# DeepFM forward pass: gathered embeddings, three-layer MLP, factorization-machine score

A Trainium2 kernel in raw Bass, and a series of changes to it. Each change is traced through the code, then its result is given.

The batch of 1024 is processed as eight tiles of 128 rows; the pool engine gathers 26 embedding rows per sample into `emb[p]`, while the sync queue streams 18 weight chunks through four slots of `raw`. The scalar and vector engines split the fp32 operands of the three layers into a rounded high part and a low remainder, and the PE sums three products (high by high, high by low, low by high) in PSUM. Tile t's first layer on the PE is interleaved with layers two and three and the FM products of tile t - 1; transposed inputs alternate between `xT[0]` and `xT[1]`, and `Z` serves in turn as the layer-two bank and as the bank for layer three and FM. The vector engine also sums the embedding pairs and forms the score. Counting semaphores such as `x_turned`, `x_hi_ready`, `x_lo_ready`, `w_lo_ready`, `l2_done` and `z_free` order the engines.

## The inputs

The reference program's inputs, by name, type and shape:

~~~text
r_x_num: float32 [1024, 13]
r_x_cat: int32 [1024, 26]
L0_rec_bias: float32 [1]
L0_rec_w_num: float32 [13, 1]
L0_rec_lin_cat: float32 [26, 12500, 1]
L0_rec_v_num: float32 [13, 64]
L0_rec_v_cat: float32 [26, 12500, 64]
L0_rec_W1: float32 [1677, 1024]
L0_rec_b1: float32 [1024]
L0_rec_W2: float32 [1024, 512]
L0_rec_b2: float32 [512]
L0_rec_W3: float32 [512, 256]
L0_rec_b3: float32 [256]
L0_rec_Wo: float32 [256, 1]
L0_rec_bo: float32 [1]
~~~

## The kernel

This version passes the check below.

~~~python
from contextlib import ExitStack
import concourse.bass as bass
from concourse import mybir
F32 = mybir.dt.float32
F32R = mybir.dt.float32r
I32 = mybir.dt.int32
ALU = mybir.AluOpType
ACT = mybir.ActivationFunctionType
AX_X = mybir.AxisListType.X
P = 128
BATCH = 1024
TILES = BATCH // P
FIELDS = 26
VOCAB = 12500
K = 64
ROW = K + 1
PAIR = 2 * ROW
N_NUM = 13
H1, H2, H3 = 1024, 512, 256
BANK = 512
HALVES = H1 // BANK
KB = FIELDS // 2
GROUPS = (KB + 1) // 2
BLOCKS = [list(range(2 * g, min(2 * g + 2, KB))) for g in range(GROUPS)]
EARLY = 8
PART = 32
NUM_K = 3 * PART
C_FM = H1
FM_COLS = ROW + 1
NUM_COLS = C_FM + FM_COLS
Z_FM = H3
Z_SQ = Z_FM + FM_COLS
RAW_SLOTS = 4
W2_CHUNK = H1 // H2
W2_CHUNKS = (H1 // P) // W2_CHUNK
CHUNKS = KB + W2_CHUNKS + 1
IN_FLIGHT = 2
SPLIT_BEFORE = [3, 5, 8, 10, 12, 14, 15, 16, 17, 18]
LATE_TURNS = (3, 4)
GATHERED = 16
def deepfm(nc, table, x_cat, x_num, w_num, W1, W2, W3, vectors, out):
    with ExitStack() as ctx:
        def sb(name, shape, dt=F32):
            return ctx.enter_context(nc.sbuf_tensor(name, shape, dt))
        def sem(name):
            return ctx.enter_context(nc.semaphore(name))
        raw = sb("raw", [P, RAW_SLOTS * H1])
        w1_hi = sb("w1_hi", [P, KB, H1], F32R)
        w1_lo = sb("w1_lo", [P, KB, H1], F32R)
        w2_hi = sb("w2_hi", [P, H1 // P, H2], F32R)
        w2_lo = sb("w2_lo", [P, H1 // P, H2], F32R)
        w3_hi = sb("w3_hi", [P, H2 // P, H3], F32R)
        w3_lo = sb("w3_lo", [P, H2 // P, H3], F32R)
        wnum = sb("wnum", [NUM_K, NUM_COLS], F32R)
        vectors_all = sb("vectors_all", [P, H2 + 2 * H3])
        b2, b3, wo = (vectors_all[:, a:b] for a, b in ((0, H2), (H2, H2 + H3), (H2 + H3, H2 + 2 * H3)))
        vnum_sq = sb("vnum_sq", [PART, 1])
        ident = sb("ident", [P, P])
        cat = sb("cat", [P, TILES * FIELDS], I32)
        wrap = sb("wrap", [P, TILES * FIELDS], I32)
        first_row = sb("first_row", [P, TILES * FIELDS], I32)
        rows = [sb(f"rows{p}", [P, FIELDS], I32) for p in range(2)]
        emb = [sb(f"emb{p}", [P, FIELDS * ROW]) for p in range(2)]
        xnum = [sb(f"xnum{p}", [NUM_K, P]) for p in range(2)]
        xnum_r = [sb(f"xnum_r{p}", [NUM_K, P], F32R) for p in range(2)]
        xnum_sq = [sb(f"xnum_sq{p}", [PART, P]) for p in range(2)]
        x_hi = [sb(f"x_hi{s}", [P, 2 * P], F32R) for s in range(2)]
        x_lo = [sb(f"x_lo{s}", [P, 2 * P], F32R) for s in range(2)]
        h = sb("h", [P, H1 + H2])
        h1, h2 = h[:, 0:H1], h[:, H1:]
        hT_hi = [sb(f"hT_hi{s}", [P, BANK], F32R) for s in range(2)]
        hT_lo = [sb(f"hT_lo{s}", [P, BANK], F32R) for s in range(2)]
        pair_sum = sb("pair_sum", [P, PAIR])
        pair_rest = sb("pair_rest", [P, PAIR])
        emb_sum = sb("emb_sum", [P, ROW])
        emb_sq = sb("emb_sq", [P, 1])
        total = sb("total", [P, ROW])
        score = sb("score", [P, 4])
        y = sb("y", [P, TILES])
        wnum_raw = emb[1][0:NUM_K, 0:NUM_COLS]
        sq_out = raw[:, 0:KB * P]
        deep_in = raw[:, 2 * H1:2 * H1 + H3]
        deep_out = raw[:, 2 * H1 + H3:2 * H1 + 2 * H3]
        ssq_out = raw[:, 3 * H1:3 * H1 + K]
        acc = [[ctx.enter_context(nc.psum_tensor(f"acc{p}{h}", [P, BANK], F32)) for h in range(HALVES)]
               for p in range(2)]
        xT = [ctx.enter_context(nc.psum_tensor(f"xT{s}", [P, BANK], F32)) for s in range(2)]
        hT = ctx.enter_context(nc.psum_tensor("hT", [P, BANK], F32))
        Z = ctx.enter_context(nc.psum_tensor("Z", [P, BANK], F32))
        cat_loaded = sem("cat_loaded")
        wnum_loaded = sem("wnum_loaded")
        vectors_loaded = sem("vectors_loaded")
        chunk_loaded = [sem(f"chunk_loaded{s}") for s in range(RAW_SLOTS)]
        xnum_loaded = [sem(f"xnum_loaded{p}") for p in range(2)]
        gathered = [[sem(f"gathered{p}{g}") for g in range(GROUPS)] for p in range(2)]
        gather_open = sem("gather_open")
        stored = sem("stored")
        first_row_ready = sem("first_row_ready")
        ident_zero = sem("ident_zero")
        ident_ready = sem("ident_ready")
        rows_step = sem("rows_step")
        rows_ready = sem("rows_ready")
        wnum_round = sem("wnum_round")
        wnum_ready = sem("wnum_ready")
        vnum_sq_ready = sem("vnum_sq_ready")
        w_hi_ready = sem("w_hi_ready")
        w_lo_ready = sem("w_lo_ready")
        xnum_round = sem("xnum_round")
        xnum_ready = sem("xnum_ready")
        x_turned = sem("x_turned")
        x_hi_ready = sem("x_hi_ready")
        x_lo_ready = sem("x_lo_ready")
        x_used = sem("x_used")
        acc_done = [sem(f"acc_done{h}") for h in range(HALVES)]
        h1_taken = [sem(f"h1_taken{h}") for h in range(HALVES)]
        h_turned = sem("h_turned")
        h_hi_ready = sem("h_hi_ready")
        h_lo_ready = sem("h_lo_ready")
        l2_done = sem("l2_done")
        h2_taken = sem("h2_taken")
        l3_done = sem("l3_done")
        fm_done = sem("fm_done")
        z_free = sem("z_free")
        pairs_summed = sem("pairs_summed")
        sum_done = sem("sum_done")
        sq_done = sem("sq_done")
        squares_ready = sem("squares_ready")
        deep_done = sem("deep_done")
        total_ready = sem("total_ready")
        ssq_ready = sem("ssq_ready")
        inter_ready = sem("inter_ready")
        y_ready = sem("y_ready")
        def slot(p, g):
            return (p * GROUPS + g) % 2
        def group_no(t, g):
            return t * GROUPS + g
        def pairs(p, k0, k1):
            return emb[p][:, :].rearrange("b (k e) -> b k e", e=PAIR)[:, k0:k1, :]
        def chunk_slot(j):
            return j % RAW_SLOTS
        def chunk_raw(j):
            return raw[:, chunk_slot(j) * H1:(chunk_slot(j) + 1) * H1]
        def chunk_split(j):
            if j < KB:
                return w1_hi[:, j, :], w1_lo[:, j, :]
            if j < KB + W2_CHUNKS:
                b = (j - KB) * W2_CHUNK
                return [w[:, b:b + W2_CHUNK, :].rearrange("p b n -> p (b n)") for w in (w2_hi, w2_lo)]
            return [w[:, :, :].rearrange("p b n -> p (b n)") for w in (w3_hi, w3_lo)]
        def chunks_before(n):
            return range(SPLIT_BEFORE[n - 1] if n else 0, SPLIT_BEFORE[n]) if n < len(SPLIT_BEFORE) else []
        block = ctx.enter_context(nc.Block())
        @block.sync
        def _(sp):
            sp.dma_start(cat[:, :], x_cat).then_inc(cat_loaded, 16)
            def load_xnum(t, p):
                sp.dma_start(xnum[p][:, :], x_num[:, bass.ds(t * P, P)]).then_inc(xnum_loaded[p], 16)
            def load_chunk(j):
                if j >= IN_FLIGHT:
                    sp.wait_ge(chunk_loaded[chunk_slot(j - IN_FLIGHT)], 16 * ((j - IN_FLIGHT) // RAW_SLOTS + 1))
                if j >= RAW_SLOTS:
                    sp.wait_ge(w_lo_ready, j - RAW_SLOTS + 1)
                if j < KB:
                    src = W1[j * P:(j + 1) * P, :]
                    dst = chunk_raw(j)
                elif j < KB + W2_CHUNKS:
                    b = (j - KB) * W2_CHUNK
                    src = W2.rearrange("(b p) n -> p b n", p=P)[:, b:b + W2_CHUNK, :]
                    dst = chunk_raw(j).rearrange("p (b n) -> p b n", n=H2)
                else:
                    src = W3.rearrange("(b p) n -> p b n", p=P)
                    dst = chunk_raw(j).rearrange("p (b n) -> p b n", n=H3)
                sp.dma_start(dst, src).then_inc(chunk_loaded[chunk_slot(j)], 16)
            sp.dma_start(wnum_raw, w_num).then_inc(wnum_loaded, 16)
            load_xnum(0, 0)
            for j in range(RAW_SLOTS):
                load_chunk(j)
            load_xnum(1, 1)
            for j in range(RAW_SLOTS, CHUNKS):
                load_chunk(j)
            sp.dma_start(vectors_all[:, :], vectors.to_broadcast((P, H2 + 2 * H3))).then_inc(vectors_loaded, 16)
            with sp.Fori(0, (TILES - 2) // 2) as i:
                for p in range(2):
                    sp.wait_ge(xnum_ready, 2 * i + p + 1)
                    load_xnum(2 * i + p + 2, p)
            sp.wait_ge(y_ready, TILES)
            sp.dma_start(out, y[:, :]).then_inc(stored, 16)
            sp.wait_ge(stored, 16)
        @block.gpsimd
        def _(pool):
            pool.iota(first_row[:, :].rearrange("p (t f) -> p t f", f=FIELDS),
                      pattern=[[0, TILES], [VOCAB, FIELDS]], base=0, channel_multiplier=0).then_inc(first_row_ready, 1)
            pool.memset(ident[:, :], 0.0).then_inc(ident_zero, 1)
            pool.wait_ge(ident_zero, 1)
            pool.affine_select(out=ident[:, :], in_=ident[:, :], compare_op=ALU.not_equal, fill=1.0, base=0,
                               pattern=[[-1, P]], channel_multiplier=1).then_inc(ident_ready, 1)
            def gather(t, p):
                pool.wait_ge(rows_ready, t + 1)
                pool.sem_inc(gather_open, 1)
                for f in range(FIELDS):
                    pool.indirect_dma_start(
                        emb[p][:, f * ROW:(f + 1) * ROW], None, table,
                        bass.IndirectOffsetOnAxis(ap=rows[p][:, f:f + 1], axis=0),
                    ).then_inc(gathered[p][f // 4], GATHERED)
            gather(0, 0)
            pool.wait_ge(wnum_ready, 1)
            pool.wait_ge(vnum_sq_ready, 1)
            gather(1, 1)
            with pool.Fori(0, (TILES - 2) // 2) as i:
                for p in range(2):
                    pool.wait_ge(x_turned, group_no(2 * i + p + 1, 0))
                    pool.wait_ge(sum_done, 2 * i + p + 1)
                    pool.wait_ge(sq_done, 2 * i + p + 1)
                    gather(2 * i + p + 2, p)
        @block.tensor
        def _(pe):
            def turn_x(t, p, g, use):
                pe.wait_ge(gathered[p][g], 2 * len(BLOCKS[g]) * GATHERED * use)
                for n, k in enumerate(BLOCKS[g]):
                    mm = pe.transpose(xT[slot(p, g)][:, n * P:(n + 1) * P], pairs(p, k, k + 1)[:, 0, 1:1 + P],
                                      ident[:, :])
                mm.then_inc(x_turned, 1)
            def layer1_num(t, p, h):
                pe.wait_ge(xnum_ready, t + 1)
                pe.matmul(acc[p][h][:, :], xnum_r[p][:, :], wnum[:, h * BANK:(h + 1) * BANK],
                          start=True, stop=False)
            def layer1(t, p, g, split_waits=False, between=None, late=False):
                s, last = slot(p, g), g == GROUPS - 1
                pe.wait_ge(x_hi_ready, group_no(t, g) + 1)
                for h in range(HALVES):
                    cols = slice(h * BANK, (h + 1) * BANK)
                    for n, k in enumerate(BLOCKS[g]):
                        if split_waits and h == 0:
                            pe.wait_ge(w_lo_ready, k + 1)
                        xh = x_hi[s][:, n * P:(n + 1) * P]
                        pe.matmul(acc[p][h][:, :], xh, w1_hi[:, k, cols], start=False, stop=False)
                        pe.matmul(acc[p][h][:, :], xh, w1_lo[:, k, cols], start=False, stop=False)
                    if h == 0:
                        pe.wait_ge(x_lo_ready, group_no(t, g) + 1)
                    elif between and late:
                        between()
                    for n, k in enumerate(BLOCKS[g]):
                        mm = pe.matmul(acc[p][h][:, :], x_lo[s][:, n * P:(n + 1) * P], w1_hi[:, k, cols],
                                       start=False, stop=last and k == BLOCKS[g][-1])
                    if last:
                        mm.then_inc(acc_done[h], 1)
                    if h == 0 and between and not late:
                        between()
                if not last:
                    mm.then_inc(x_used, 1)
            def turn_h1(t, half, bank):
                pe.wait_ge(h1_taken[half], t + 1)
                for n in range(BANK // P):
                    mm = pe.transpose(bank[:, n * P:(n + 1) * P], h1[:, half * BANK + n * P:half * BANK + (n + 1) * P],
                                      ident[:, :])
                mm.then_inc(h_turned, 1)
            def layer2(t, ks, bank, c0=0, c1=H2, between=None):
                for k in ks:
                    half, n = divmod(k, BANK // P)
                    if k % W2_CHUNK == 0 or k == ks[0]:
                        pe.wait_ge(w_lo_ready, KB + k // W2_CHUNK + 1)
                    if n == 0 or k == ks[0]:
                        pe.wait_ge(h_hi_ready, 3 * t + half + 1)
                    hh = hT_hi[half][:, n * P:(n + 1) * P]
                    pe.matmul(bank[:, 0:c1 - c0], hh, w2_hi[:, k, c0:c1], start=(k == 0), stop=False)
                    pe.matmul(bank[:, 0:c1 - c0], hh, w2_lo[:, k, c0:c1], start=False, stop=False)
                if between:
                    between()
                for k in ks:
                    half, n = divmod(k, BANK // P)
                    if n == 0 or k == ks[0]:
                        pe.wait_ge(h_lo_ready, 3 * t + half + 1)
                    mm = pe.matmul(bank[:, 0:c1 - c0], hT_lo[half][:, n * P:(n + 1) * P], w2_hi[:, k, c0:c1],
                                   start=False, stop=(k == H1 // P - 1))
                if ks[-1] == H1 // P - 1:
                    mm.then_inc(l2_done, 1)
            def turn_h2(taken, bank, c0=0, c1=H2):
                pe.wait_ge(h2_taken, taken)
                for n in range((c1 - c0) // P):
                    mm = pe.transpose(bank[:, n * P:(n + 1) * P], h2[:, c0 + n * P:c0 + (n + 1) * P], ident[:, :])
                mm.then_inc(h_turned, 1)
            def fm_numeric(t, p, bank):
                pe.matmul(bank[:, Z_FM:Z_FM + FM_COLS], xnum_r[p][:, :], wnum[:, C_FM:C_FM + FM_COLS],
                          start=True, stop=True)
                pe.matmul(bank[:, Z_SQ:Z_SQ + 1], xnum_sq[p][:, :], vnum_sq[:, :], start=True,
                          stop=True).then_inc(fm_done, 1)
            def layer3(split, ks, hi, lo, bank, between=None):
                pe.wait_ge(h_hi_ready, split)
                for n, k in enumerate(ks):
                    pe.matmul(bank[:, 0:H3], hi[:, n * P:(n + 1) * P], w3_hi[:, k, :], start=(k == 0), stop=False)
                    pe.matmul(bank[:, 0:H3], hi[:, n * P:(n + 1) * P], w3_lo[:, k, :], start=False, stop=False)
                if between:
                    between()
                pe.wait_ge(h_lo_ready, split)
                for n, k in enumerate(ks):
                    mm = pe.matmul(bank[:, 0:H3], lo[:, n * P:(n + 1) * P], w3_hi[:, k, :], start=False,
                                   stop=(k == H2 // P - 1))
                if ks[-1] == H2 // P - 1:
                    mm.then_inc(l3_done, 1)
            def tile(t, p, use, first=False):
                if first:
                    turn_x(t, p, 0, use)
                    pe.wait_ge(wnum_ready, 1)
                    pe.wait_ge(vnum_sq_ready, 1)
                layer1_num(t, p, 0)
                if not first:
                    turn_h1(t - 1, 0, hT)
                layer1_num(t, p, 1)
                if not first:
                    turn_h1(t - 1, 1, xT[slot(p, 1)])
                    pe.wait_ge(z_free, t)
                    layer2(t - 1, [0, 1, 2], Z, between=lambda: turn_x(t, p, 0, use))
                for g in range(GROUPS):
                    if not first:
                        if g == 0:
                            layer2(t - 1, [3, 4, 5], Z)
                        if g == 1:
                            layer2(t - 1, [6, 7], Z)
                        if g == 2:
                            turn_h2(t, hT)
                        if g == 3:
                            fm_numeric(t - 1, 1 - p, Z)
                            pe.wait_ge(w_lo_ready, CHUNKS)
                            layer3(3 * t, range(H2 // P), hT_hi[0], hT_lo[0], Z)
                    if g == GROUPS - 1:
                        layer1(t, p, g, first)
                    else:
                        layer1(t, p, g, first, lambda: turn_x(t, p, g + 1, use), late=first and g in LATE_TURNS)
            pe.wait_ge(ident_ready, 1)
            tile(0, 0, 1, first=True)
            with pe.Fori(0, (TILES - 2) // 2) as i:
                tile(2 * i + 1, 1, i + 1)
                tile(2 * i + 2, 0, i + 2)
            t, p = TILES - 1, (TILES - 1) % 2
            tile(t, p, TILES // 2)
            turn_h1(t, 0, hT)
            fm_numeric(t, p, acc[1 - p][1])
            turn_h1(t, 1, xT[0])
            layer2(t, range(H1 // P), acc[1 - p][0], 0, H2 // 2)
            layer2(t, range(H1 // P // 2), acc[p][0], H2 // 2, H2)
            turn_h2(t + 1, xT[1], 0, H2 // 2)
            layer2(t, range(H1 // P // 2, H1 // P), acc[p][0], H2 // 2, H2)
            pe.wait_ge(z_free, t + 1)
            layer3(3 * (t + 1), [0, 1], x_hi[0], x_lo[0], Z, between=lambda: turn_h2(t + 2, hT, H2 // 2, H2))
            layer3(3 * (t + 1) + 1, [2, 3], x_hi[1], x_lo[1], Z)
        @block.scalar
        def _(act):
            def split_hi(j):
                act.wait_ge(chunk_loaded[chunk_slot(j)], 16 * (j // RAW_SLOTS + 1))
                act.activation(chunk_split(j)[0], chunk_raw(j), ACT.Copy).then_inc(w_hi_ready, 1)
            def x_part(t, p, g, first=False):
                s, n = slot(p, g), len(BLOCKS[g]) * P
                act.wait_ge(x_turned, group_no(t, g) + 1)
                if g >= 2:
                    act.wait_ge(x_used, x_uses(t, g - 2))
                elif not first:
                    if g == 0:
                        act.wait_ge(x_used, x_uses(t - 1, GROUPS - 2))
                    else:
                        act.wait_ge(acc_done[1], t)
                act.activation(x_hi[s][:, 0:n], xT[s][:, 0:n], ACT.Copy).then_inc(x_hi_ready, 1)
            def x_uses(t, g):
                return t * (GROUPS - 1) + g + 1
            def take_h1(t, p):
                act.wait_ge(acc_done[0], t + 1)
                act.activation(h1[:, 0:BANK], acc[p][0][:, :], ACT.Copy).then_inc(h1_taken[0], 1)
            def h_part(turned, bank, hi):
                act.wait_ge(h_turned, turned)
                act.activation(hi, bank, ACT.Relu).then_inc(h_hi_ready, 1)
            def squares(p):
                act.activation(sq_out.rearrange("b (k e) -> b k e", e=P), pairs(p, 0, KB)[:, :, 1:1 + P],
                               ACT.Square, accum_out=emb_sq[:, :]).then_inc(sq_done, 1)
            def tile(t, p, first=False):
                def split_chunks(n):
                    if first:
                        for j in chunks_before(GROUPS + n):
                            split_hi(j)
                take_h1(t - 1, 1 - p)
                h_part(3 * t - 2, hT[:, :], hT_hi[0][:, :])
                h_part(3 * t - 1, xT[slot(p, 1)][:, :], hT_hi[1][:, :])
                split_chunks(0)
                x_part(t, p, 0)
                split_chunks(1)
                x_part(t, p, 1)
                split_chunks(2)
                x_part(t, p, 2)
                h_part(3 * t, hT[:, :], hT_hi[0][:, :])
                split_chunks(3)
                x_part(t, p, 3)
                if first:
                    act.wait_ge(w_lo_ready, CHUNKS)
                else:
                    act.wait_ge(squares_ready, t - 1)
                squares(1 - p)
                x_part(t, p, 4)
                x_part(t, p, 5)
                x_part(t, p, 6)
            act.wait_ge(wnum_loaded, 16)
            act.activation(wnum[:, :], wnum_raw, ACT.Copy).then_inc(wnum_round, 1)
            for g in range(GROUPS):
                for j in chunks_before(g):
                    split_hi(j)
                x_part(0, 0, g, first=True)
            tile(1, 1, first=True)
            with act.Fori(0, (TILES - 2) // 2) as i:
                for p in range(2):
                    tile(2 * i + 2 + p, p)
            t, p = TILES - 1, (TILES - 1) % 2
            take_h1(t, p)
            h_part(3 * t + 1, hT[:, :], hT_hi[0][:, :])
            h_part(3 * t + 2, xT[0][:, :], hT_hi[1][:, :])
            act.wait_ge(squares_ready, t)
            squares(p)
            for half in range(2):
                h_part(3 * t + 3 + half, [xT[1], hT][half][:, 0:H2 // 2], x_hi[half][:, :])
        @block.vector
        def _(dve):
            def row_numbers(a, b, out, done, n):
                dve.tensor_scalar(wrap[:, a:b], cat[:, a:b], 0.0, float(VOCAB), ALU.is_lt,
                                  ALU.mult).then_inc(rows_step, 1)
                dve.wait_ge(rows_step, 2 * n + 1)
                dve.scalar_tensor_tensor(out=cat[:, a:b], in0=cat[:, a:b], scalar=float(VOCAB - 1), in1=wrap[:, a:b],
                                         op0=ALU.min, op1=ALU.add).then_inc(rows_step, 1)
                dve.wait_ge(rows_step, 2 * n + 2)
                dve.scalar_tensor_tensor(out=out, in0=cat[:, a:b], scalar=0.0, in1=first_row[:, a:b],
                                         op0=ALU.max, op1=ALU.add).then_inc(done, 1)
            def split_wnum():
                dve.wait_ge(wnum_loaded, 16)
                dve.scalar_tensor_tensor(out=total[0:PART, 0:K], in0=wnum_raw[0:PART, C_FM:C_FM + K], scalar=1.0,
                                         in1=wnum_raw[0:PART, C_FM:C_FM + K], op0=ALU.mult, op1=ALU.mult,
                                         accum_out=vnum_sq[:, :]).then_inc(vnum_sq_ready, 1)
                dve.wait_ge(wnum_round, 1)
                dve.tensor_tensor(wnum[2 * PART:NUM_K, :], wnum_raw[2 * PART:NUM_K, :],
                                  wnum[2 * PART:NUM_K, :].bitcast(F32), ALU.subtract).then_inc(wnum_ready, 1)
            def split_xnum(t, p, use):
                dve.wait_ge(xnum_loaded[p], 16 * use)
                dve.tensor_copy(xnum_r[p][:, :], xnum[p][:, :]).then_inc(xnum_round, 1)
                dve.tensor_tensor(xnum_sq[p][:, :], xnum[p][0:PART, :], xnum[p][0:PART, :], ALU.mult)
                dve.wait_ge(xnum_round, t + 1)
                dve.tensor_tensor(xnum_r[p][PART:2 * PART, :], xnum[p][PART:2 * PART, :],
                                  xnum_r[p][PART:2 * PART, :].bitcast(F32), ALU.subtract).then_inc(xnum_ready, 1)
            def split_lo(j):
                hi, lo = chunk_split(j)
                dve.wait_ge(w_hi_ready, j + 1)
                dve.tensor_tensor(lo, chunk_raw(j), hi.bitcast(F32), ALU.subtract).then_inc(w_lo_ready, 1)
            def take_rows(t, p):
                dve.tensor_copy(rows[p][:, :], cat[:, bass.ds(t * FIELDS, FIELDS)]).then_inc(rows_ready, 1)
            def x_part(t, p, g):
                s, n = slot(p, g), len(BLOCKS[g]) * P
                dve.wait_ge(x_hi_ready, group_no(t, g) + 1)
                dve.tensor_tensor(x_lo[s][:, 0:n], xT[s][:, 0:n], x_hi[s][:, 0:n].bitcast(F32),
                                  ALU.subtract).then_inc(x_lo_ready, 1)
            def take_h1(t, p):
                dve.wait_ge(acc_done[1], t + 1)
                dve.tensor_copy(h1[:, BANK:H1], acc[p][1][:, :]).then_inc(h1_taken[1], 1)
            def take_h2(l2, bank, c0=0, c1=H2):
                dve.wait_ge(l2_done, l2)
                dve.tensor_tensor(h2[:, c0:c1], bank[:, 0:c1 - c0], b2[:, c0:c1], ALU.add).then_inc(h2_taken, 1)
            def h_part(split, bank, hi, lo):
                dve.wait_ge(h_hi_ready, split)
                dve.scalar_tensor_tensor(out=lo, in0=bank, scalar=0.0, in1=hi.bitcast(F32),
                                         op0=ALU.max, op1=ALU.subtract).then_inc(h_lo_ready, 1)
            def sum_pairs(p, k0, k1, out):
                dve.tensor_reduce(out[:, :], pairs(p, k0, k1).rearrange("b k e -> b e k"), AX_X,
                                  ALU.add).then_inc(pairs_summed, 1)
            def sum_halves(n):
                dve.wait_ge(pairs_summed, n)
                dve.tensor_tensor(emb_sum[:, 0:K], pair_sum[:, 1:1 + K], pair_sum[:, 1 + K:1 + 2 * K], ALU.add)
                dve.tensor_tensor(emb_sum[:, K:ROW], pair_sum[:, 0:1], pair_sum[:, PAIR - 1:PAIR],
                                  ALU.add).then_inc(sum_done, 1)
            def fm_read(t, bank):
                dve.wait_ge(fm_done, t + 1)
                dve.wait_ge(sum_done, t + 1)
                dve.tensor_tensor(total[:, :], emb_sum[:, :], bank[:, Z_FM:Z_FM + ROW], ALU.add).then_inc(total_ready, 1)
                dve.wait_ge(sq_done, t + 1)
                dve.tensor_tensor(score[:, 2:3], bank[:, Z_SQ:Z_SQ + 1], emb_sq[:, :],
                                  ALU.add).then_inc(squares_ready, 1)
            def deep_read(t):
                dve.wait_ge(l3_done, t + 1)
                dve.tensor_tensor(deep_in, Z[:, 0:H3], b3, ALU.add).then_inc(z_free, 1)
            def fm_score(t):
                dve.wait_ge(total_ready, t + 1)
                dve.scalar_tensor_tensor(out=ssq_out, in0=total[:, 0:K], scalar=1.0, in1=total[:, 0:K], op0=ALU.mult,
                                         op1=ALU.mult, accum_out=score[:, 0:1]).then_inc(ssq_ready, 1)
                dve.wait_ge(squares_ready, t + 1)
                dve.wait_ge(ssq_ready, t + 1)
                dve.tensor_scalar(score[:, 3:4], score[:, 0:1], score[:, 2:3], 0.5, ALU.subtract,
                                  ALU.mult).then_inc(inter_ready, 1)
            def deep_score(t):
                dve.wait_ge(z_free, t + 2)
                dve.scalar_tensor_tensor(out=deep_out, in0=deep_in, scalar=0.0, in1=wo, op0=ALU.max,
                                         op1=ALU.mult, accum_out=score[:, 1:2]).then_inc(deep_done, 1)
                dve.wait_ge(deep_done, t + 1)
                dve.wait_ge(inter_ready, t + 1)
                dve.scalar_tensor_tensor(out=y[:, bass.ds(t, 1)], in0=score[:, 3:4], scalar=total[:, K:ROW],
                                         in1=score[:, 1:2], op0=ALU.add, op1=ALU.add).then_inc(y_ready, 1)
            def tile(t, p, use, first=False):
                staging = not isinstance(use, int) or use > 0
                def split_chunks(n):
                    if first:
                        for j in chunks_before(GROUPS + n):
                            split_lo(j)
                take_h1(t - 1, 1 - p)
                h_part(3 * t - 2, hT[:, :], hT_hi[0][:, :], hT_lo[0][:, :])
                h_part(3 * t - 1, xT[slot(p, 1)][:, :], hT_hi[1][:, :], hT_lo[1][:, :])
                split_chunks(0)
                x_part(t, p, 0)
                split_chunks(1)
                x_part(t, p, 1)
                split_chunks(2)
                if first:
                    dve.wait_ge(vectors_loaded, 16)
                take_h2(t, Z)
                x_part(t, p, 2)
                h_part(3 * t, hT[:, :], hT_hi[0][:, :], hT_lo[0][:, :])
                split_chunks(3)
                x_part(t, p, 3)
                sum_pairs(1 - p, 0, KB, pair_sum)
                sum_halves(t)
                x_part(t, p, 4)
                fm_read(t - 1, Z)
                deep_read(t - 1)
                fm_score(t - 1)
                deep_score(t - 1)
                x_part(t, p, 5)
                if staging:
                    stage_next(t + 1, 1 - p, use)
                else:
                    sum_pairs(p, 0, EARLY, pair_sum)
                x_part(t, p, 6)
            def stage_next(t, p, use):
                dve.wait_ge(l3_done, t - 1)
                split_xnum(t, p, use)
            dve.wait_ge(cat_loaded, 16)
            dve.wait_ge(first_row_ready, 1)
            row_numbers(0, FIELDS, rows[0][:, :], rows_ready, 0)
            row_numbers(FIELDS, TILES * FIELDS, cat[:, FIELDS:], rows_step, 1)
            dve.wait_ge(rows_step, 5)
            take_rows(1, 1)
            split_wnum()
            split_xnum(0, 0, 1)
            for g in range(GROUPS):
                for j in chunks_before(g):
                    split_lo(j)
                if g == GROUPS - 1:
                    split_xnum(1, 1, 1)
                x_part(0, 0, g)
            dve.memset(score[:, :], 0.0).then_inc(z_free, 1)
            take_rows(2, 0)
            tile(1, 1, 2, first=True)
            with dve.Fori(0, (TILES - 4) // 2) as i:
                for p in range(2):
                    t = 2 * i + 2 + p
                    take_rows(t + 1, 1 - p)
                    tile(t, p, i + 2 + p)
            t = TILES - 2
            take_rows(t + 1, 1)
            tile(t, 0, TILES // 2)
            t, p = TILES - 1, (TILES - 1) % 2
            tile(t, p, 0)
            take_h1(t, p)
            h_part(3 * t + 1, hT[:, :], hT_hi[0][:, :], hT_lo[0][:, :])
            h_part(3 * t + 2, xT[0][:, :], hT_hi[1][:, :], hT_lo[1][:, :])
            sum_pairs(p, EARLY, KB, pair_rest)
            dve.wait_ge(pairs_summed, t + 2)
            dve.tensor_tensor(pair_sum[:, :], pair_sum[:, :], pair_rest[:, :], ALU.add).then_inc(pairs_summed, 1)
            sum_halves(t + 3)
            fm_read(t, acc[1 - p][1])
            fm_score(t)
            for half in range(2):
                take_h2(t + 1 + half, [acc[1 - p][0], acc[p][0]][half], half * H2 // 2, (half + 1) * H2 // 2)
                h_part(3 * t + 3 + half, [xT[1], hT][half][:, 0:H2 // 2], x_hi[half][:, :], x_lo[half][:, :])
            deep_read(t)
            deep_score(t)
def kernel(r_x_num, r_x_cat, L0_rec_bias, L0_rec_w_num, L0_rec_lin_cat, L0_rec_v_num, L0_rec_v_cat, L0_rec_W1,
           L0_rec_b1, L0_rec_W2, L0_rec_b2, L0_rec_W3, L0_rec_b3, L0_rec_Wo, L0_rec_bo):
    import numpy as np
    import concourse.bacc as bacc
    from concourse.bass_utils import run_bass_kernel_spmd as run
    table = np.empty((FIELDS, VOCAB, ROW), np.float32)
    table[0::2, :, 0:1], table[0::2, :, 1:] = np.asarray(L0_rec_lin_cat)[0::2], np.asarray(L0_rec_v_cat)[0::2]
    table[1::2, :, :K], table[1::2, :, K:] = np.asarray(L0_rec_v_cat)[1::2], np.asarray(L0_rec_lin_cat)[1::2]
    table = table.reshape(FIELDS * VOCAB, ROW)
    x_part = np.zeros((PART, BATCH), np.float32)
    x_part[:N_NUM] = np.asarray(r_x_num).reshape(P, TILES, N_NUM).transpose(2, 1, 0).reshape(N_NUM, BATCH)
    x_part[N_NUM:N_NUM + 2] = 1.0
    w_part = np.zeros((PART, NUM_COLS), np.float32)
    w_part[:N_NUM, :H1] = np.asarray(L0_rec_W1)[:N_NUM]
    w_part[N_NUM, :H1] = np.asarray(L0_rec_b1)
    w_part[:N_NUM, C_FM:C_FM + K] = np.asarray(L0_rec_v_num)
    w_part[:N_NUM, C_FM + K] = np.asarray(L0_rec_w_num)[:, 0]
    w_part[N_NUM, C_FM + K] = np.asarray(L0_rec_bias)[0]
    w_part[N_NUM + 1, C_FM + K] = np.asarray(L0_rec_bo)[0]
    arrays = {
        "table": table,
        "x_cat": np.asarray(r_x_cat).reshape(P, TILES * FIELDS),
        "x_num": np.concatenate([x_part] * 3),
        "w_num": np.concatenate([w_part] * 3),
        "W1": np.asarray(L0_rec_W1)[N_NUM:],
        "W2": np.asarray(L0_rec_W2),
        "W3": np.asarray(L0_rec_W3),
        "vectors": np.concatenate([np.asarray(a).reshape(-1) for a in (L0_rec_b2, L0_rec_b3, L0_rec_Wo)]).reshape(1, -1),
    }
    nc = bacc.Bacc("TRN2", target_bir_lowering=False, num_devices=1)
    arrays = {f"in_{name}": np.ascontiguousarray(a) for name, a in arrays.items()}
    args = [nc.dram_tensor(name, a.shape, mybir.dt.from_np(a.dtype), kind="ExternalInput").ap()
            for name, a in arrays.items()]
    out = nc.dram_tensor("out", (P, TILES), F32, kind="ExternalOutput").ap()
    deepfm(nc, *args, out)
    return run(nc, [arrays], core_ids=[0]).results[0]["out"].reshape(BATCH, 1)
~~~

## The check

Each version is built for the chip and then run in the instruction-level simulator with its race detector on. The run must end, and the outputs must be finite and agree with the reference within bounds. A version can fail by a data race (a PSUM bank conflict among them), a semaphore race, a deadlock, NaN or inf, wrong values, a read of memory that it has not written, or a refusal by the build. The simulator fills memory that was never written with NaN and refuses most reads of bytes that still belong to an earlier tile.

## Change 1, to the kernel above

~~~diff
--- before.py
+++ after.py
@@ -237,14 +237,12 @@
                         pe.matmul(acc[p][h][:, :], xh, w1_lo[:, k, cols], start=False, stop=False)
                     if h == 0:
                         pe.wait_ge(x_lo_ready, group_no(t, g) + 1)
-                    elif between and late:
-                        between()
                     for n, k in enumerate(BLOCKS[g]):
                         mm = pe.matmul(acc[p][h][:, :], x_lo[s][:, n * P:(n + 1) * P], w1_hi[:, k, cols],
                                        start=False, stop=last and k == BLOCKS[g][-1])
                     if last:
                         mm.then_inc(acc_done[h], 1)
-                    if h == 0 and between and not late:
+                    if h == 0 and between:
                         between()
                 if not last:
                     mm.then_inc(x_used, 1)
~~~

Every non-last `layer1` group, including first-tile groups 3 and 4, now issues `turn_x` for the next group right after the `h == 0` matmuls, and the `late` branch is gone. Two things are to be checked: whether both `x_part` readers have finished with the `xT` slot that the earlier `turn_x` overwrites, and whether its `gathered` wait can be met without the `h == 1` matmuls it now precedes.

`turn_x(t, p, g + 1, use)` fills `xT[slot(p, g + 1)]`, and because `slot` alternates it replaces, from g = 1 on, group g - 1. That group has two readers: the scalar `x_part`, which raises `x_hi_ready`, and the vector `x_part`, which waits for that and raises `x_lo_ready`. For tile 0 and g = 3 the call puts group 4 over group 2 in `xT[0]`. The PE has by then passed `pe.wait_ge(x_lo_ready, group_no(t, g) + 1)`, a count of 4, made up by groups 0 to 3, so both readers of group 2 are done. For g = 4 the count is 5, which covers group 3 in `xT[1]`.

The two moved turns wait for 2 * 2 * 16 = 64 on `gathered[0][4]` and `gathered[0][5]`. `gather(0, 0)` issues fields 16 to 19 and 20 to 23 at 16 each, which gives 64 and 64, and it waits only for `rows_ready` at 1, which the vector engine raises without the PE. The `h == 1` matmuls yield `x_used`; `x_part` of group 4 needs 3 of those, already given by groups 0 to 2. The earlier turns depend on nothing issued behind them.

Verdict: it passes the check.

Result: the version passed the check.

## Change 2, on top of change 1

~~~diff
--- before.py
+++ after.py
@@ -22,7 +22,6 @@
 KB = FIELDS // 2
 GROUPS = (KB + 1) // 2
 BLOCKS = [list(range(2 * g, min(2 * g + 2, KB))) for g in range(GROUPS)]
-EARLY = 8
 PART = 32
 NUM_K = 3 * PART
 C_FM = H1
@@ -35,8 +34,7 @@
 W2_CHUNKS = (H1 // P) // W2_CHUNK
 CHUNKS = KB + W2_CHUNKS + 1
 IN_FLIGHT = 2
-SPLIT_BEFORE = [3, 5, 8, 10, 12, 14, 15, 16, 17, 18]
-LATE_TURNS = (3, 4)
+SPLIT_BEFORE = [3, 5, 8, 10, 12, 14, 15, 15, 16, 17, 18]
 GATHERED = 16
 def deepfm(nc, table, x_cat, x_num, w_num, W1, W2, W3, vectors, out):
     with ExitStack() as ctx:
@@ -71,7 +69,6 @@
         hT_hi = [sb(f"hT_hi{s}", [P, BANK], F32R) for s in range(2)]
         hT_lo = [sb(f"hT_lo{s}", [P, BANK], F32R) for s in range(2)]
         pair_sum = sb("pair_sum", [P, PAIR])
-        pair_rest = sb("pair_rest", [P, PAIR])
         emb_sum = sb("emb_sum", [P, ROW])
         emb_sq = sb("emb_sq", [P, 1])
         total = sb("total", [P, ROW])
@@ -121,7 +118,7 @@
         l3_done = sem("l3_done")
         fm_done = sem("fm_done")
         z_free = sem("z_free")
-        pairs_summed = sem("pairs_summed")
+        sum_pairs = sem("sum_pairs")
         sum_done = sem("sum_done")
         sq_done = sem("sq_done")
         squares_ready = sem("squares_ready")
@@ -220,11 +217,12 @@
                     mm = pe.transpose(xT[slot(p, g)][:, n * P:(n + 1) * P], pairs(p, k, k + 1)[:, 0, 1:1 + P],
                                       ident[:, :])
                 mm.then_inc(x_turned, 1)
-            def layer1_num(t, p, h):
+            def layer1_num(t, p):
                 pe.wait_ge(xnum_ready, t + 1)
-                pe.matmul(acc[p][h][:, :], xnum_r[p][:, :], wnum[:, h * BANK:(h + 1) * BANK],
-                          start=True, stop=False)
-            def layer1(t, p, g, split_waits=False, between=None, late=False):
+                for h in range(HALVES):
+                    pe.matmul(acc[p][h][:, :], xnum_r[p][:, :], wnum[:, h * BANK:(h + 1) * BANK],
+                              start=True, stop=False)
+            def layer1(t, p, g, split_waits=False, between=None):
                 s, last = slot(p, g), g == GROUPS - 1
                 pe.wait_ge(x_hi_ready, group_no(t, g) + 1)
                 for h in range(HALVES):
@@ -300,11 +298,9 @@
                     turn_x(t, p, 0, use)
                     pe.wait_ge(wnum_ready, 1)
                     pe.wait_ge(vnum_sq_ready, 1)
-                layer1_num(t, p, 0)
+                layer1_num(t, p)
                 if not first:
                     turn_h1(t - 1, 0, hT)
-                layer1_num(t, p, 1)
-                if not first:
                     turn_h1(t - 1, 1, xT[slot(p, 1)])
                     pe.wait_ge(z_free, t)
                     layer2(t - 1, [0, 1, 2], Z, between=lambda: turn_x(t, p, 0, use))
@@ -320,10 +316,10 @@
                             fm_numeric(t - 1, 1 - p, Z)
                             pe.wait_ge(w_lo_ready, CHUNKS)
                             layer3(3 * t, range(H2 // P), hT_hi[0], hT_lo[0], Z)
-                    if g == GROUPS - 1:
+                    if g < GROUPS - 1:
+                        layer1(t, p, g, first, lambda: turn_x(t, p, g + 1, use))
+                    else:
                         layer1(t, p, g, first)
-                    else:
-                        layer1(t, p, g, first, lambda: turn_x(t, p, g + 1, use), late=first and g in LATE_TURNS)
             pe.wait_ge(ident_ready, 1)
             tile(0, 0, 1, first=True)
             with pe.Fori(0, (TILES - 2) // 2) as i:
@@ -331,15 +327,16 @@
                 tile(2 * i + 2, 0, i + 2)
             t, p = TILES - 1, (TILES - 1) % 2
             tile(t, p, TILES // 2)
+            fm_numeric(t, p, acc[1 - p][1])
             turn_h1(t, 0, hT)
-            fm_numeric(t, p, acc[1 - p][1])
             turn_h1(t, 1, xT[0])
             layer2(t, range(H1 // P), acc[1 - p][0], 0, H2 // 2)
             layer2(t, range(H1 // P // 2), acc[p][0], H2 // 2, H2)
             turn_h2(t + 1, xT[1], 0, H2 // 2)
             layer2(t, range(H1 // P // 2, H1 // P), acc[p][0], H2 // 2, H2)
             pe.wait_ge(z_free, t + 1)
-            layer3(3 * (t + 1), [0, 1], x_hi[0], x_lo[0], Z, between=lambda: turn_h2(t + 2, hT, H2 // 2, H2))
+            layer3(3 * (t + 1), [0, 1], x_hi[0], x_lo[0], Z)
+            turn_h2(t + 2, hT, H2 // 2, H2)
             layer3(3 * (t + 1) + 1, [2, 3], x_hi[1], x_lo[1], Z)
         @block.scalar
         def _(act):
@@ -458,11 +455,10 @@
                 dve.wait_ge(h_hi_ready, split)
                 dve.scalar_tensor_tensor(out=lo, in0=bank, scalar=0.0, in1=hi.bitcast(F32),
                                          op0=ALU.max, op1=ALU.subtract).then_inc(h_lo_ready, 1)
-            def sum_pairs(p, k0, k1, out):
-                dve.tensor_reduce(out[:, :], pairs(p, k0, k1).rearrange("b k e -> b e k"), AX_X,
-                                  ALU.add).then_inc(pairs_summed, 1)
-            def sum_halves(n):
-                dve.wait_ge(pairs_summed, n)
+            def sum_fields(t, p):
+                dve.tensor_reduce(pair_sum[:, :], pairs(p, 0, KB).rearrange("b k e -> b e k"), AX_X,
+                                  ALU.add).then_inc(sum_pairs, 1)
+                dve.wait_ge(sum_pairs, t + 1)
                 dve.tensor_tensor(emb_sum[:, 0:K], pair_sum[:, 1:1 + K], pair_sum[:, 1 + K:1 + 2 * K], ALU.add)
                 dve.tensor_tensor(emb_sum[:, K:ROW], pair_sum[:, 0:1], pair_sum[:, PAIR - 1:PAIR],
                                   ALU.add).then_inc(sum_done, 1)
@@ -513,8 +509,7 @@
                 h_part(3 * t, hT[:, :], hT_hi[0][:, :], hT_lo[0][:, :])
                 split_chunks(3)
                 x_part(t, p, 3)
-                sum_pairs(1 - p, 0, KB, pair_sum)
-                sum_halves(t)
+                sum_fields(t - 1, 1 - p)
                 x_part(t, p, 4)
                 fm_read(t - 1, Z)
                 deep_read(t - 1)
@@ -523,8 +518,6 @@
                 x_part(t, p, 5)
                 if staging:
                     stage_next(t + 1, 1 - p, use)
-                else:
-                    sum_pairs(p, 0, EARLY, pair_sum)
                 x_part(t, p, 6)
             def stage_next(t, p, use):
                 dve.wait_ge(l3_done, t - 1)
@@ -559,10 +552,7 @@
             take_h1(t, p)
             h_part(3 * t + 1, hT[:, :], hT_hi[0][:, :], hT_lo[0][:, :])
             h_part(3 * t + 2, xT[0][:, :], hT_hi[1][:, :], hT_lo[1][:, :])
-            sum_pairs(p, EARLY, KB, pair_rest)
-            dve.wait_ge(pairs_summed, t + 2)
-            dve.tensor_tensor(pair_sum[:, :], pair_sum[:, :], pair_rest[:, :], ALU.add).then_inc(pairs_summed, 1)
-            sum_halves(t + 3)
+            sum_fields(t, p)
             fm_read(t, acc[1 - p][1])
             fm_score(t)
             for half in range(2):
~~~

The schedule is simplified: one full field sum per tile, both `layer1_num` halves together, `fm_numeric` and `turn_h2` reordered at the end, and chunks 15 to 17 split one step later. Two things are to be checked: whether each `w_lo_ready` count that `layer2` and `layer3` await is reachable before the DVE waits on their results, and whether the DVE has read `acc[1 - p][1]` before the final `fm_numeric` overwrites it.

The new `SPLIT_BEFORE` ends 14, 15, 15, 16, 17, 18, so chunks 0 to 14 are split before tile 1, and inside it `split_chunks(0)` is empty while calls 1, 2 and 3 take chunks 15, 16 and 17. `layer2` on blocks 0 to 2 needs `w_lo_ready` at 15, already there, and its `between` turns group 0. That frees `x_part(t, p, 0)`, after which chunk 15 gives the 16 that blocks 3 to 5 await. `layer1` group 0 then turns group 1; behind that `x_part`, chunk 16 gives the 17 for blocks 6 and 7, still ahead of `take_h2` and its `l2_done` wait. Chunk 17 gives 18 right after `h_part(3 * t, ...)`, ahead of `deep_read` and its `l3_done` wait.

The final `fm_numeric` writes `acc[0][1]`, last filled by tile 6. Its reader is `take_h1(6, 0)`, which raises `h1_taken[1]` to 7. The PE passed that count in tile 7, in `turn_h1(t - 1, 1, xT[slot(p, 1)])`, before the tail began. The tail's `layer2` calls use `acc[0][0]` and `acc[1][0]`, so the FM columns stay for `fm_read`. `layer1_num` now fills `acc[p][1]` sooner, but the reader of its old contents, `take_h1(t - 2, p)`, was awaited by `turn_h1` in tile t - 1. The moved `turn_h2` waits for `h2_taken` at 9, which rests on the `layer2` calls issued ahead of it, and the first tail `layer3` needs only the 24th split, from the earlier `turn_h2`.

Verdict: it passes the check.

Result: the version passed the check.

## Change 3, on top of change 2

~~~diff
--- before.py
+++ after.py
@@ -280,13 +280,11 @@
                           start=True, stop=True)
                 pe.matmul(bank[:, Z_SQ:Z_SQ + 1], xnum_sq[p][:, :], vnum_sq[:, :], start=True,
                           stop=True).then_inc(fm_done, 1)
-            def layer3(split, ks, hi, lo, bank, between=None):
+            def layer3(split, ks, hi, lo, bank):
                 pe.wait_ge(h_hi_ready, split)
                 for n, k in enumerate(ks):
                     pe.matmul(bank[:, 0:H3], hi[:, n * P:(n + 1) * P], w3_hi[:, k, :], start=(k == 0), stop=False)
                     pe.matmul(bank[:, 0:H3], hi[:, n * P:(n + 1) * P], w3_lo[:, k, :], start=False, stop=False)
-                if between:
-                    between()
                 pe.wait_ge(h_lo_ready, split)
                 for n, k in enumerate(ks):
                     mm = pe.matmul(bank[:, 0:H3], lo[:, n * P:(n + 1) * P], w3_hi[:, k, :], start=False,
@@ -501,7 +499,6 @@
                 x_part(t, p, 0)
                 split_chunks(1)
                 x_part(t, p, 1)
-                split_chunks(2)
                 if first:
                     dve.wait_ge(vectors_loaded, 16)
                 take_h2(t, Z)
~~~

The `between` hook of `layer3` is deleted, and so is the vector engine's `split_chunks(2)` call in `tile`, while the scalar engine keeps its own. Two things are to be checked: whether every chunk's low part, including chunk 16 of `w2_lo`, is still written before it is read, and whether `w_lo_ready` reaches the count `layer2` awaits before `take_h2` waits on `l2_done`.

`SPLIT_BEFORE` has 15, 16, 17, 18 as its last four entries, so in tile 1 `split_chunks(2)` stands for chunk 16 alone. Chunk 16 is `w2_hi` and `w2_lo` blocks 6 and 7, since (16 - 13) * 2 = 6. The scalar engine still writes the high part, but the deleted line was the only place where the vector engine called `split_lo(16)`. Blocks 6 and 7 of `w2_lo` have no writer.

With chunks 0 to 15 split, `w_lo_ready` is 16. The PE reaches `layer2(t - 1, [6, 7], Z)` at `g == 1`, and for k = 6 `pe.wait_ge(w_lo_ready, KB + k // W2_CHUNK + 1)` asks for 13 + 3 + 1 = 17. The last matmul of that call would raise `l2_done` to 1.

The vector engine, past `x_part(t, p, 1)` and `vectors_loaded`, goes straight to `take_h2(t, Z)`, which waits for `l2_done` at 1. Its only remaining `split_lo`, for chunk 17, lies behind that wait. The PE needs a vector increment, the vector engine needs the PE's, and neither moves: a deadlock.

Verdict: it deadlocks.

Result: the version deadlocked.

~~~text
DeadlockException: Deadlock detected!
simulate(): machine quiescent with 14 timeline(s) still parked — deadlock:
  Core 0: DVE waits for PE, PE waits for DVE.
  The program has branches, so an instruction said to be still to come may never run.
  Core 0: DVE is stuck at I-1695 (TensorTensor, kernel.py:451): l2_done (Sem148) is 0 and must be >= 1. PE I-720 (Matmult, kernel.py:269) would add 1, but comes 6 instructions after I-713, where PE is stuck; 4 more instructions would add to it.
  Core 0: PE is stuck at I-713 (EventSemaphore, just before kernel.py
~~~

## Change 4, on top of change 2

~~~diff
--- before.py
+++ after.py
@@ -280,13 +280,11 @@
                           start=True, stop=True)
                 pe.matmul(bank[:, Z_SQ:Z_SQ + 1], xnum_sq[p][:, :], vnum_sq[:, :], start=True,
                           stop=True).then_inc(fm_done, 1)
-            def layer3(split, ks, hi, lo, bank, between=None):
+            def layer3(split, ks, hi, lo, bank):
                 pe.wait_ge(h_hi_ready, split)
                 for n, k in enumerate(ks):
                     pe.matmul(bank[:, 0:H3], hi[:, n * P:(n + 1) * P], w3_hi[:, k, :], start=(k == 0), stop=False)
                     pe.matmul(bank[:, 0:H3], hi[:, n * P:(n + 1) * P], w3_lo[:, k, :], start=False, stop=False)
-                if between:
-                    between()
                 pe.wait_ge(h_lo_ready, split)
                 for n, k in enumerate(ks):
                     mm = pe.matmul(bank[:, 0:H3], lo[:, n * P:(n + 1) * P], w3_hi[:, k, :], start=False,
@@ -501,10 +499,10 @@
                 x_part(t, p, 0)
                 split_chunks(1)
                 x_part(t, p, 1)
-                split_chunks(2)
                 if first:
                     dve.wait_ge(vectors_loaded, 16)
                 take_h2(t, Z)
+                split_chunks(2)
                 x_part(t, p, 2)
                 h_part(3 * t, hT[:, :], hT_hi[0][:, :], hT_lo[0][:, :])
                 split_chunks(3)
~~~

The `between` hook of `layer3` is deleted, and the vector engine's `split_chunks(2)` moves from before `take_h2` to after it. Two things are to be checked: whether no `layer3` caller still passes `between`, and whether the `l2_done` count that `take_h2` awaits can be reached with only the `w_lo_ready` increments issued before it.

The three `layer3` calls, one in `tile` and two in the tail, each pass `split`, `ks`, `hi`, `lo` and `bank` and nothing more. The deleted hook was never entered in the version it starts from, so removing it leaves the PE's stream as it was.

In tile 1 `split_chunks(1)` and `split_chunks(2)` stand for chunks 15 and 16. When the vector engine has finished `x_part(t, p, 1)`, chunks 0 to 15 are split and `w_lo_ready` is 16. The next semaphore it needs from the PE is in `take_h2(t, Z)`: `l2_done` at 1.

That increment hangs on the last matmul of `layer2(t - 1, [6, 7], Z)`. Before block 6 the PE stops at `pe.wait_ge(w_lo_ready, KB + k // W2_CHUNK + 1)`, which is 17. The seventeenth increment is that of `split_lo(16)`, now issued after `take_h2`. The vector queue is strictly first in, first out, as the Trainium skill's PSUM page says, so the split cannot pass the waiting `take_h2`. The PE waits for chunk 16 and chunk 16 waits for the PE: a deadlock.

Verdict: it deadlocks.

Result: the version deadlocked.

~~~text
DeadlockException: Deadlock detected!
simulate(): machine quiescent with 15 timeline(s) still parked — deadlock:
  Core 0: DVE waits for PE, PE waits for DVE.
  The program has branches, so an instruction said to be still to come may never run.
  Core 0: DVE is stuck at I-1695 (TensorTensor, kernel.py:451): l2_done (Sem148) is 0 and must be >= 1. PE I-720 (Matmult, kernel.py:269) would add 1, but co
~~~

## Change 5, to the kernel above

~~~diff
--- before.py
+++ after.py
@@ -333,15 +333,16 @@
                 tile(2 * i + 2, 0, i + 2)
             t, p = TILES - 1, (TILES - 1) % 2
             tile(t, p, TILES // 2)
+            fm_numeric(t, p, acc[1 - p][1])
             turn_h1(t, 0, hT)
-            fm_numeric(t, p, acc[1 - p][1])
             turn_h1(t, 1, xT[0])
             layer2(t, range(H1 // P), acc[1 - p][0], 0, H2 // 2)
             layer2(t, range(H1 // P // 2), acc[p][0], H2 // 2, H2)
             turn_h2(t + 1, xT[1], 0, H2 // 2)
             layer2(t, range(H1 // P // 2, H1 // P), acc[p][0], H2 // 2, H2)
             pe.wait_ge(z_free, t + 1)
-            layer3(3 * (t + 1), [0, 1], x_hi[0], x_lo[0], Z, between=lambda: turn_h2(t + 2, hT, H2 // 2, H2))
+            layer3(3 * (t + 1), [0, 1], x_hi[0], x_lo[0], Z)
+            turn_h2(t + 2, hT, H2 // 2, H2)
             layer3(3 * (t + 1) + 1, [2, 3], x_hi[1], x_lo[1], Z)
         @block.scalar
         def _(act):
~~~

After the last tile, `fm_numeric` is issued before the first `turn_h1`, and `turn_h2` into `hT` follows the first `layer3` call instead of running inside it. Two things are to be checked: whether `take_h1` of the previous tile has read `acc[1 - p][1]` before `fm_numeric` overwrites it, and whether the first `layer3` call's `h_lo_ready` wait is satisfiable without the later `turn_h2`.

The tail has t = 7 and p = 1, so `fm_numeric` writes `acc[0][1]`, which last held tile 6's second half. Its reader is the vector engine's `take_h1(6, 0)`, which raises `h1_taken[1]` to 7. In `tile(7, 1, 4)` the PE already passed that count in `turn_h1(t - 1, 1, xT[slot(p, 1)])`, and it passed `xnum_ready` at 8 in `layer1_num`. Neither rests on the tail's `turn_h1`. Later tail matmuls go to `acc[0][0]`, `acc[1][0]` and `Z`, so the columns stay for `fm_read`.

The first tail `layer3` waits for `h_hi_ready` and `h_lo_ready` at 24. Tiles 0 to 6 give 21 each, the two `turn_h1` halves make 23, and the 24th comes from `turn_h2(t + 1, xT[1], 0, H2 // 2)`, issued earlier. The vector `h_part` for 24 follows `take_h2` on `l2_done` at 8. Next it takes the second half on `l2_done` at 9, raised by the `layer2` call before `layer3`. That makes `h2_taken` 9, all that the moved `turn_h2` needs. Only the second `layer3`, behind it, asks for 25, so no wait looks ahead.

Verdict: it passes the check.

Result: the version passed the check.

## Change 6, on top of change 2

~~~diff
--- before.py
+++ after.py
@@ -280,13 +280,11 @@
                           start=True, stop=True)
                 pe.matmul(bank[:, Z_SQ:Z_SQ + 1], xnum_sq[p][:, :], vnum_sq[:, :], start=True,
                           stop=True).then_inc(fm_done, 1)
-            def layer3(split, ks, hi, lo, bank, between=None):
+            def layer3(split, ks, hi, lo, bank):
                 pe.wait_ge(h_hi_ready, split)
                 for n, k in enumerate(ks):
                     pe.matmul(bank[:, 0:H3], hi[:, n * P:(n + 1) * P], w3_hi[:, k, :], start=(k == 0), stop=False)
                     pe.matmul(bank[:, 0:H3], hi[:, n * P:(n + 1) * P], w3_lo[:, k, :], start=False, stop=False)
-                if between:
-                    between()
                 pe.wait_ge(h_lo_ready, split)
                 for n, k in enumerate(ks):
                     mm = pe.matmul(bank[:, 0:H3], lo[:, n * P:(n + 1) * P], w3_hi[:, k, :], start=False,
@@ -505,6 +503,7 @@
                 if first:
                     dve.wait_ge(vectors_loaded, 16)
                 take_h2(t, Z)
+                split_chunks(2)
                 x_part(t, p, 2)
                 h_part(3 * t, hT[:, :], hT_hi[0][:, :], hT_lo[0][:, :])
                 split_chunks(3)
~~~

The `between` hook of `layer3` is deleted, and the vector engine gets an additional `split_chunks(2)` call after `take_h2`, with the earlier one kept. Two things are to be checked: whether a `w_lo_ready` count of `CHUNKS` still means that `w3_lo` is written and its `raw` slot read, and whether the PE has finished reading the `w2_lo` blocks that the additional call writes.

In tile 1 `split_chunks(2)` is chunk 16 and `split_chunks(3)` is chunk 17, the one holding `W3`. `split_lo(16)` now runs twice. Chunks 0 to 15 give `w_lo_ready` 16, the first call 17, and the call after `take_h2` gives 18, which is `CHUNKS`, while `split_lo(17)` is still to come behind `h_part(3 * t, ...)`.

The PE therefore passes `pe.wait_ge(w_lo_ready, CHUNKS)` without chunk 17. What is left before the first `layer3` matmul is `h_hi_ready` at 3, raised by the scalar engine's `h_part(3 * t, ...)`. The very next scalar instruction is `split_hi(17)`, which writes `w3_hi`. Nothing orders that write before the matmul's read of `w3_hi[:, 0, :]`: a data race, real on a chip too. `w3_lo` is equally open. `squares` also passes its `CHUNKS` wait early and can overwrite slot 1 of `raw` under `split_lo(17)`, a further conflict; the one reported is the `w3_hi` read.

The second write of `w2_lo` blocks 6 and 7 follows `l2_done` at 1, raised by the last matmul of `layer2` on those blocks, so those reads are finished.

Verdict: it fails with a data race.

Result: the version failed with a data race.

~~~text
RaceCondition: Single-core race (core 0)
READ(w3_hi) without proper synchronization with prior op WRITE(w3_hi) which is Activation instruction #33, but this READ is only synchronized with Activation instructions through #32.
Prior Instruction I-1427 : ACT Activation wait:S[chunk_loaded1]>=80 out=[dt.float32r@w3_hi_set:[[1024, 128], [1, 1024]]] in=[dt.float32@raw_set+1024:[[4096, 128], [1, 1024]], 0, 1, 0] func=ActivationFunctionType.Copy  update:S[w_hi_ready]++1
Current Instruction I-770 :  PE Matmult wait:S[h_hi_ready]>=R[PE_tmp_767] out=[dt.float32@Z_set:[[512, 128], [1, 256]]] in=[dt.float32r@w3_hi_set:[[1024, 128], [1, 256]], dt.float32r@hT_hi0_set:[[512, 128], [1, 128]]] start_tensor_calc=True stop_tensor_calc=False tile_size=(128, 128) tile_position=(0, 0) 
~~~
